# A change to a kernel

A Trainium2 kernel in raw Bass. Each change is traced through the code before it is run; then its result is given, and at the end why.

## The inputs

From the reference program:

~~~python
kernel_name = 'mk_prb_d1_jaxref_r8_8b841f'
~~~

The reference program's inputs, by name, type and shape:

~~~text
L0_attn_x: float32 [4, 1024, 128]
L0_attn_W_in: float32 [128, 128]
L0_attn_Kx: float32 [64, 1, 3]
L0_attn_Kz: float32 [64, 1, 3]
L0_attn_W_xproj: float32 [24, 64]
L0_attn_W_dt: float32 [64, 8]
L0_attn_b_dt: float32 [64]
L0_attn_A_log: float32 [64, 8]
L0_attn_D: float32 [64]
L0_attn_W_out: float32 [128, 128]
L0_ffn_w12: float32 [8, 512, 128]
L0_ffn_w3: float32 [8, 128, 256]
L0_ffn_gate_w: float32 [8, 128]
~~~

## The kernel

This version passes the check below. Parts that the changes do not touch are left out, as marked.

~~~python
from contextlib import ExitStack
import concourse.bass as bass
from concourse import mybir
ALU = mybir.AluOpType
ACT = mybir.ActivationFunctionType
AX_X = mybir.AxisListType.X
F32 = mybir.dt.float32
F32R = mybir.dt.float32r
P = 128
GROUP = 512
TILES = GROUP // P
LN_EPS = 1e-5
CLIP_MIN = 1e-4
# ... lines 14 to 21 stand in the diff
        self.sem, self.per, self.base = sem, per, base
    def at(self, window, done):
        return window * self.per + (self.base + done)
def mixer_moe_kernel(nc, x, w_in_t, conv_taps, wx_bc_t, wx_dt, w_dt_t, b_dt, a_log, d_skip, w_out_y, w_out_yz,
                     w12_t, w3_t, gate_t, select, ident, rank_key, out):
    BATCHES, L, D = x.shape
    GROUPS = L // GROUP
    EXPERTS, H2 = w12_t.shape[1:]
    HB = H2 // 2 // P
    UNITS = EXPERTS
    HALVES = HB
    INNER = w_out_yz.shape[0] // 2
    NJ = a_log.shape[1]
# ... lines 35 to 37 left out
    x_v = x.rearrange("b (g t p) d -> b g p t d", g=GROUPS, p=P)
    out_v = out.rearrange("b (g t p) d -> b g p t d", g=GROUPS, p=P)
    with ExitStack() as ctx:
        def sb(name, shape, dt=F32):
            return ctx.enter_context(nc.sbuf_tensor(name, shape, dt))
        def stage(name, per, base=0):
            return Stage(ctx.enter_context(nc.semaphore(name)), per, base)
        def event(name):
            return ctx.enter_context(nc.semaphore(name))
        w12_f = sb("w12_f", [P, EXPERTS, H2])
        w12_hi = sb("w12_hi", [P, EXPERTS, H2], F32R)
        w12_lo = sb("w12_lo", [P, EXPERTS, H2], F32R)
        w3_sb = sb("w3_sb", [P, EXPERTS, HB, D])
# ... lines 51 to 60 left out
        taps = sb("taps", [P, 3])
# ... lines 62 to 73 left out
        wy_in = sb("wy_in", [P, D])
        wy_neg = sb("wy_neg", [P, D])
        wyz_in = sb("wyz_in", [P, D])
# ... lines 77 to 96 stand in the diff
        score = sb("score", [P, TILES, EXPERTS])
        score2 = sb("score2", [P, TILES, EXPERTS])
# ... lines 99 to 102 left out
        one_hot = [sb(f"one_hot{n}", [P, TILES, EXPERTS]) for n in range(2)]
        margin = sb("margin", [P, TILES])
        lean = sb("lean", [P, TILES])
# ... lines 106 to 111 stand in the diff
        conv = sb("conv", [P, GROUP])
        xz = sb("xz", [P, GROUP])
        xx = sb("xx", [P, GROUP])
        bc = sb("bc", [P, GROUP])
        bc_r = sb("bc_r", [P, GROUP], F32R)
        pre = sb("pre", [INNER, GROUP])
        pre_exp = sb("pre_exp", [INNER, GROUP])
        delta = sb("delta", [P, GROUP])
        decay = [sb(f"decay{j}", [P, GROUP]) for j in range(NJ)]
        bx = [sb(f"bx{j}", [P, GROUP]) for j in range(NJ)]
        state = [[sb(f"state{s}{j}", [P, GROUP]) for j in range(NJ)] for s in range(2)]
        mix = sb("mix", [P, TILES, D])
        h_ps = [ctx.enter_context(nc.psum_tensor(f"h_ps{a}", [P, 2, GROUP], F32)) for a in range(2)]
        y_ps = [ctx.enter_context(nc.psum_tensor(f"y_ps{s}", [P, TILES, D], F32)) for s in range(2)]
        s_ps = [ctx.enter_context(nc.psum_tensor(f"s_ps{s}", [P, GROUP], F32)) for s in range(2)]
# ... lines 127 to 135 stand in the diff
        w12_hi_done = event("w12_hi_done")
        w12_lo_done = event("w12_lo_done")
# ... lines 138 to 143 left out
        bn_done = stage("bn_done", TILES, 2 * TILES)
        rstd_step = stage("rstd_step", RSTD_STEPS, 2 * RSTD_STEPS)
        xn_done = stage("xn_done", TILES, 2 * TILES)
        xt_full = stage("xt_full", 1, 2)
        xt_hi_done = stage("xt_hi_done", 1, 2)
        xt_lo_done = stage("xt_lo_done", 1, 2)
# ... lines 150 to 155 stand in the diff
        silu_done = stage("silu_done", UNITS * HALVES)
        hid_done = stage("hid_done", UNITS * HALVES, 2)
# ... lines 158 to 163 stand in the diff
        proj_full = stage("proj_full", 1)
        bc_tanh_done = stage("bc_tanh_done", 1)
# ... lines 166 to 172 stand in the diff
        bx_done = stage("bx_done", NJ)
        drive_done = stage("drive_done", NJ)
        scan_done = stage("scan_done", NJ)
        c_state_done = stage("c_state_done", NJ)
        state_sum_step = stage("state_sum_step", NJ - 1)
# ... lines 178 to 184 stand in the diff
            return s_ps[(g * len(USES) + USES.index(use)) % 2]
        def first_bank(use):
            return s_ps[FIRST_USES.index(use) % 2]
        def flat(t):
            return t[:, :, :].rearrange("p t d -> p (t d)")
        comb_ps = flat(y_ps[1])
        SMALL = ((id_sb, ident), (win_f, w_in_t), (gate_f, gate_t), (key_sb, rank_key))
        LATE = ((sel_f, select), (taps, conv_taps), (wx_dt_sb, wx_dt), (w_dt_sb, w_dt_t), (b_dt_sb, b_dt),
# ... lines 193 to 223 stand in the diff
                pool.sem_inc(st.sem, st.base)
            for s in range(2):
                pool.sem_inc(out_stored[s], 16)
            pool.sem_inc(xt_moved[0], 32)
            nc.gpsimd.memset(wp[:, :], 0.0).then_inc(consts_set, 1)
            nc.gpsimd.memset(power[:, :], -0.5).then_inc(consts_set, 1)
            nc.gpsimd.memset(quarter[:, :], 0.25).then_inc(consts_set, 1)
# ... lines 231 to 237 stand in the diff
                nc.gpsimd.tensor_tensor(mean_gap[:, :], even[:, :, 1], odd[:, :, 1], ALU.subtract)
# ... lines 239 to 278 stand in the diff
        @block.scalar
        def _(act):
# ... lines 281 to 286 stand in the diff
                if halo:
                    nc.scalar.copy(h_in[0][:, GROUP + 1:GROUP + 2], ps[:, 0:1])
# ... lines 289 to 302 stand in the diff
            act.wait_ge(late_loaded, 16 * len(LATE))
            nc.scalar.copy(sel_r[INNER:P, :, :], sel_f[INNER:P, :, :]).then_inc(sel_done, 1)
# ... lines 305 to 313 left out
            nc.scalar.activation(a_ln[:, :], a_exp[:, :], ACT.Ln, bias=1.0).then_inc(a_act_step, 1)
            nc.scalar.preload_act_table_set("silu_and_others")
            for e in range(1, EXPERTS):
# ... lines 317 to 326 stand in the diff
                    def conv_silu():
                        act.wait_ge(conv_stepped.sem, conv_stepped.at(w, 3))
                        nc.scalar.activation(xz[:, :], conv[:, :], ACT.Silu).then_inc(xz_done.sem, 1)
                        nc.scalar.activation(xx[0:INNER, :], conv[0:INNER, :], ACT.Silu).then_inc(xz_done.sem, 1)
                        nc.scalar.activation(xx[INNER:P, :], conv[0:INNER, :], ACT.Silu).then_inc(xz_done.sem, 1)
# ... lines 332 to 388 stand in the diff
                                                          in1=score[:, :, :], op0=ALU.mult, op1=ALU.add)
                elif n == MARGIN_STEP:
                    last = nc.vector.tensor_tensor(margin[:, :], top[0][:, :], top[1][:, :], ALU.subtract)
                elif n == 13:
                    nc.vector.tensor_tensor(both[:, :, :], one_hot[0][:, :, :], one_hot[1][:, :, :], ALU.add)
                    last = nc.vector.tensor_tensor(apart[:, :, :], one_hot[0][:, :, :], one_hot[1][:, :, :], ALU.subtract)
                elif n == 14:
                    dve.wait_ge(lean_done.sem, lean_done.at(w, 1))
                    last = nc.vector.scalar_tensor_tensor(out=leaned[:, :, :], in0=apart[:, :, :], scalar=0.5,
                                                          in1=wide(lean), op0=ALU.mult, op1=ALU.mult)
# ... lines 399 to 426 stand in the diff
                                           op0=ALU.mult, op1=ALU.max).then_inc(a_dve_step, 1)
            nc.vector.tensor_scalar(wy_neg[:, :], wy_in[:, :], -1.0, None, ALU.mult).then_inc(w_out_done, 1)
            nc.vector.tensor_scalar(wxz[0:INNER, :], wyz_in[0:INNER, :], d_sb[:, 0:1], None, ALU.mult).then_inc(w_out_done, 1)
            nc.vector.tensor_copy(wxz[INNER:P, :], wyz_in[INNER:P, :]).then_inc(w_out_done, 1)
            dve.wait_ge(a_act_step, 2)
            nc.vector.scalar_tensor_tensor(out=a_sum[:, :], in0=a_in[:, :], scalar=0.0, in1=a_ln[:, :],
                                           op0=ALU.max, op1=ALU.add).then_inc(a_dve_step, 1)
            dve.wait_ge(a_dve_step, 2)
            nc.vector.tensor_scalar(a_neg[:, :], a_sum[:, :], A_MIN, -1.0, ALU.add, ALU.mult).then_inc(a_dve_step, 1)
            for e in range(1, EXPERTS):
# ... lines 437 to 449 stand in the diff
                        nc.vector.tensor_tensor(hid[u % 2][a][:, :], h_ps[a][:, 1, :], g_sb[a][:, :], ALU.mult).then_inc(hid_done.sem, 1)
                    def gate(u):
                        dve.wait_ge(y_full.sem, y_full.at(w, u + 1))
                        dve.wait_ge(acc_done.sem, acc_done.at(w, u - 1 if u > 1 else u - 2))
                        if u == 0:
                            dve.wait_ge(gate_stepped.sem, gate_stepped.at(w - 2, GATE_STEPS))
# ... lines 456 to 463 stand in the diff
                                                           in1=conv[:, :], op0=ALU.mult, op1=ALU.add).then_inc(conv_stepped.sem, 1)
                    def keep_pre():
                        dve.wait_ge(proj_full.sem, proj_full.at(w, 1))
# ... lines 467 to 474 stand in the diff
                    def b_times_x(j):
                        dve.wait_ge(bc_full.sem, bc_full.at(w, j + 1))
                        if j == 0:
# ... lines 478 to 488 stand in the diff
                        nc.vector.scalar_tensor_tensor(out=bx[j][:, :], in0=decay[j][:, :], scalar=1.0, in1=bx[j][:, :],
                                                       op0=ALU.subtract, op1=ALU.mult).then_inc(drive_done.sem, 1)
                    def scan(j):
                        dve.wait_ge(drive_done.sem, drive_done.at(w, j + 1))
                        first = 0.0 if g == 0 else state[0][j][:, GROUP - 1:GROUP]
                        nc.vector.tensor_tensor_scan(state[g][j][:, :], decay[j][:, :], bx[j][:, :], first, ALU.mult, ALU.add).then_inc(scan_done.sem, 1)
                    def c_times_state(j):
# ... lines 496 to 553 stand in the diff
                pe.wait_ge(xn_done.sem, xn_done.at(w, TILES))
                for t in range(TILES):
                    last = nc.tensor.transpose(ps[:, t * P:(t + 1) * P], xn[:, t, :], id_sb[:, :])
# ... lines 557 to 561 left out
            def scores(w, hi, lo, ps):
                pe.wait_ge(xt_lo_done.sem, xt_lo_done.at(w, 1))
                for t in range(TILES):
                    c = slice(t * P, (t + 1) * P)
                    last = three_pass(ps[:, t * EXPERTS:(t + 1) * EXPERTS], hi[:, c], lo[:, c],
                                      gate_hi[:, :], gate_lo[:, :])
                last.then_inc(score_full.sem, 1)
            def project_in(w, hi, lo, ps):
                three_pass(ps[:, :], win_hi[:, :], win_lo[:, :], hi[:, :], lo[:, :]).then_inc(h_in_full.sem, 1)
            pe.wait_ge(small_loaded, 16 * len(SMALL))
            transpose_xn(-2, first_bank("xt-2"))
# ... lines 573 to 579 stand in the diff
            project_in(-1, new_hi, new_lo, first_bank("h_in-1"))
            pe.wait_ge(late_loaded, 16 * len(LATE))
# ... lines 582 to 588 stand in the diff
                for g in range(GROUPS):
                    w = i * GROUPS + g
                    def hidden(u, a):
                        if g == 0 and a == 0:
                            pe.wait_ge(w12_lo_done, u + 1)
                        if u == 0 and a == 0:
                            pe.wait_ge(xt_moved[g], 32 * i + 32)
                        pe.wait_ge(hid_done.sem, hid_done.at(w, HALVES * u + a - 1))
                        for part in range(2):
                            c = slice((part * HALVES + a) * P, (part * HALVES + a + 1) * P)
# ... lines 599 to 606 stand in the diff
                            for a in range(HALVES):
                                last = nc.tensor.matmul(y_ps[u % 2][:, t, :], hid[u % 2][a][:, t * P:(t + 1) * P], w3_sb[:, u, a, :],
                                                        start=(a == 0), stop=(a == HALVES - 1))
                        last.then_inc(y_full.sem, 1)
                    def project():
                        pe.wait_ge(xz_done.sem, xz_done.at(w, 1))
                        nc.tensor.matmul(bank(g, "proj")[:, :], wp[:, :], xz[0:INNER, :], start=True, stop=True).then_inc(proj_full.sem, 1)
                    def spread(n):
                        if n == 0:
                            pe.wait_ge(bc_split.sem, bc_split.at(w, 2))
# ... lines 617 to 626 stand in the diff
                            pe.wait_ge(c_state_done.sem, c_state_done.at(w, n - NJ - 1))
                        nc.tensor.matmul(bank(g, f"bc{n}")[:, :], sel_r[INNER:P, n, :], bc_r[INNER:P, :], start=True, stop=True).then_inc(bc_full.sem, 1)
                    def project_out():
                        pe.wait_ge(state_sum_step.sem, state_sum_step.at(w, 3))
                        for t in range(TILES):
                            c = slice(t * P, (t + 1) * P)
                            nc.tensor.matmul(bank(g, "mix")[:, c], bx[0][:, c], wy_neg[:, :], start=True, stop=False)
# ... lines 634 to 666 stand in the diff
def kernel(**inputs):
# ... lines 668 to 678 left out
    experts, d, hidden = w3.shape
    nj = dstate * inner // P
    a_log = arr("L0_attn_A_log").T.reshape(nj, P).T
    taps = np.concatenate([arr("L0_attn_Kx")[:, 0, :], arr("L0_attn_Kz")[:, 0, :]], axis=0)
# ... lines 683 to 715 left out
~~~

## The check

Each version is built for the chip and then run in the instruction-level simulator with its race detector on. The run must end, and the outputs must be finite and agree with the reference within bounds. A version can fail by a data race, a semaphore race, a deadlock, NaN or inf, wrong values, a read of memory that it has not written, or a refusal by the build. The simulator fills memory that was never written with NaN and refuses most reads of bytes that still belong to an earlier tile.

## Change 1, to the kernel above

~~~diff
--- before.py
+++ after.py
@@ -14,8 +14,8 @@
 A_MIN = 1e-4
 PRE_MAX = 20.0
 LOWEST = -3.0e38
-GATE_STEPS = 16
-RSTD_STEPS = 5
+GATE_STEPS = 15
+RSTD_STEPS = 6
 MARGIN_STEP = 8
 class Stage:
     def __init__(self, sem, per, base=0):
@@ -77,20 +77,21 @@
         wxz = sb("wxz", [P, D])
         power = sb("power", [P, TILES])
         quarter = sb("quarter", [P, TILES])
-        x_sb = [sb(f"x_sb{s}", [P, TILES, D]) for s in range(2)]
+        WINDOWS = BATCHES * GROUPS
+        x_sb = sb("x_sb", [P, WINDOWS, TILES, D])
         xt_hi = [sb(f"xt_hi{s}", [P, GROUP], F32R) for s in range(2)]
         xt_lo = [sb(f"xt_lo{s}", [P, GROUP], F32R) for s in range(2)]
         new_hi = sb("new_hi", [P, GROUP], F32R)
         new_lo = sb("new_lo", [P, GROUP], F32R)
         gates = [sb(f"gates{s}", [P, TILES, EXPERTS]) for s in range(2)]
         h_in = [sb(f"h_in{s}", [P, GROUP + 2]) for s in range(2)]
-        acc = [sb(f"acc{s}", [P, TILES, D]) for s in range(2)]
         bn = sb("bn", [P, TILES, 6])
         mean_sum = sb("mean_sum", [P, TILES])
         mean_gap = sb("mean_gap", [P, TILES])
         gap_sq = sb("gap_sq", [P, TILES])
         square_sum = sb("square_sum", [P, TILES])
-        mean = sb("mean", [P, TILES])
+        neg_mean = sb("neg_mean", [P, TILES])
+        shift = sb("shift", [P, TILES])
         var_eps = sb("var_eps", [P, TILES])
         rstd = sb("rstd", [P, TILES])
         xn = sb("xn", [P, TILES, D])
@@ -106,6 +107,7 @@
         both = sb("both", [P, TILES, EXPERTS])
         apart = sb("apart", [P, TILES, EXPERTS])
         leaned = sb("leaned", [P, TILES, EXPERTS])
+        acc = [sb(f"acc{s}", [P, TILES, D]) for s in range(2)]
         g_sb = [sb(f"g_sb{a}", [P, GROUP]) for a in range(2)]
         hid = [[sb(f"hid{s}{a}", [P, GROUP]) for a in range(HALVES)] for s in range(2)]
         gated = [sb(f"gated{s}", [P, TILES, D]) for s in range(2)]
@@ -127,9 +129,9 @@
         small_loaded = event("small_loaded")
         late_loaded = event("late_loaded")
         w12_loaded = [event(f"w12_loaded{e}") for e in range(EXPERTS)]
-        w3_loaded = event("w3_loaded")
+        w3_loaded = [event(f"w3_loaded{e}") for e in range(EXPERTS)]
         xt_moved = [event(f"xt_moved{s}") for s in range(2)]
-        x_loaded = [event(f"x_loaded{s}") for s in range(2)]
+        x_loaded = [event(f"x_loaded{s}") for s in range(3)]
         consts_set = event("consts_set")
         win_hi_done = event("win_hi_done")
         win_lo_done = event("win_lo_done")
@@ -150,6 +152,7 @@
         score_full = stage("score_full", 1, 2)
         h_in_full = stage("h_in_full", 1, 2)
         h_in_done = stage("h_in_done", 1, 2)
+        score_kept = stage("score_kept", 1, 2)
         gate_stepped = stage("gate_stepped", GATE_STEPS, 2 * GATE_STEPS)
         lean_done = stage("lean_done", 1, 2)
         h_full = stage("h_full", UNITS * HALVES, 2)
@@ -158,6 +161,7 @@
         y_full = stage("y_full", UNITS, 2)
         gated_done = stage("gated_done", UNITS, 2)
         acc_done = stage("acc_done", UNITS + 1, 2)
+        acc_loaded = [event(f"acc_loaded{s}") for s in range(2)]
         out_stored = [event(f"out_stored{s}") for s in range(2)]
         conv_stepped = stage("conv_stepped", 3)
         xz_done = stage("xz_done", 3)
@@ -166,7 +170,7 @@
         pre_done = stage("pre_done", 1)
         bc_split = stage("bc_split", 2)
         bc_full = stage("bc_full", 2 * NJ)
-        softplus_step = stage("softplus_step", 3)
+        softplus_step = stage("softplus_step", 2)
         delta_done = stage("delta_done", 1)
         decay_done = stage("decay_done", NJ)
         clip_done = stage("clip_done", NJ)
@@ -178,7 +182,7 @@
         mix_full = stage("mix_full", 1)
         mix_done = stage("mix_done", 1, 1)
         block = ctx.enter_context(nc.Block())
-        USES = (["proj"] + [f"bc{n}" for n in range(NJ)] + ["xt", "score", "h_in"]
+        USES = (["proj", "bc0", "bc1", "xt", "bc2", "bc3", "score", "h_in"]
                 + [f"bc{n}" for n in range(NJ, 2 * NJ)] + ["mix"])
         FIRST_USES = ["xt-2", "score-2", "h_in-2", "xt-1", "score-1", "h_in-1"]
         def bank(g, use):
@@ -193,31 +197,38 @@
                 (a_in, a_log), (d_sb, d_skip), (wy_in, w_out_y), (wyz_in, w_out_yz), (wx_bc_sb, wx_bc_t))
         @block.sync
         def _(sp):
-            sp.dma_start(x_sb[0][:, :, :], x_v[0, 0]).then_inc(x_loaded[0], 16)
+            def load_expert(e):
+                sp.dma_start(w12_f[:, e, :], w12_t[:, e, :]).then_inc(w12_loaded[e], 16)
+                sp.dma_start(w3_sb[:, e, :, :], w3_t[:, e, :, :]).then_inc(w3_loaded[e], 16)
+            sp.dma_start(x_sb[:, 0, :, :], x_v[0, 0]).then_inc(x_loaded[0], 16)
             for dst, src in SMALL:
                 sp.dma_start(dst[:], src).then_inc(small_loaded, 16)
-            sp.dma_start(w12_f[:, 0, :], w12_t[:, 0, :]).then_inc(w12_loaded[0], 16)
+            sp.dma_start(x_sb[:, 1, :, :], x_v[0, 1]).then_inc(x_loaded[1], 16)
+            load_expert(0)
             for dst, src in LATE:
                 sp.dma_start(dst[:], src).then_inc(late_loaded, 16)
-            sp.dma_start(x_sb[1][:, :, :], x_v[0, 1]).then_inc(x_loaded[1], 16)
-            for e in range(1, EXPERTS):
-                sp.dma_start(w12_f[:, e, :], w12_t[:, e, :]).then_inc(w12_loaded[e], 16)
-            sp.dma_start(w3_sb[:, :, :, :], w3_t).then_inc(w3_loaded, 16)
+            load_expert(1)
+            for n in range(GROUPS, WINDOWS):
+                sp.dma_start(x_sb[:, n, :, :], x_v[n // GROUPS, n % GROUPS]).then_inc(x_loaded[2], 16)
+            for e in range(2, EXPERTS):
+                load_expert(e)
             with sp.Fori(0, BATCHES) as i:
                 for g in range(GROUPS):
                     w = i * GROUPS + g
+                    sp.wait_ge(x_loaded[2], 16 * (WINDOWS - GROUPS))
+                    sp.wait_ge(x_loaded[g], 16)
+                    sp.wait_ge(out_stored[g], 16 * i + 16)
+                    sp.dma_start(acc[g][:, :, :], x_sb[:, w, :, :]).then_inc(acc_loaded[g], 16)
                     sp.wait_ge(xt_lo_done.sem, xt_lo_done.at(w - 1, 1))
                     sp.wait_ge(h_full.sem, h_full.at(w, 0))
                     sp.dma_start(xt_hi[1 - g][:, :].bitcast(F32), new_hi[:, :].bitcast(F32)).then_inc(xt_moved[1 - g], 16)
                     sp.dma_start(xt_lo[1 - g][:, :].bitcast(F32), new_lo[:, :].bitcast(F32)).then_inc(xt_moved[1 - g], 16)
-                    sp.wait_ge(acc_done.sem, acc_done.at(w, 1))
-                    sp.dma_start(x_sb[g][:, :, :], x_v[(i + 1) % BATCHES, g]).then_inc(x_loaded[g], 16)
                     sp.wait_ge(acc_done.sem, acc_done.at(w, UNITS + 1))
                     sp.dma_start(out_v[i, g], acc[g][:, :, :]).then_inc(out_stored[g], 16)
             for g in range(GROUPS):
                 sp.wait_ge(out_stored[g], 16 * (BATCHES + 1))
-                sp.wait_ge(x_loaded[g], 16 * (BATCHES + 1))
             sp.wait_ge(xt_moved[0], 32 * (BATCHES + 1))
+            sp.wait_ge(xt_moved[1], 32 * BATCHES)
         @block.gpsimd
         def _(pool):
             for st in (h_full, hid_done, y_full, gated_done, acc_done, mix_done):
@@ -231,7 +242,7 @@
             nc.gpsimd.memset(h_in[0][:, 0:1], 0.0).then_inc(consts_set, 1)
             nc.gpsimd.memset(h_in[1][:, GROUP + 1:GROUP + 2], 0.0).then_inc(consts_set, 1)
             pool.wait_ge(consts_set, 5)
-            def inverse_deviation(w):
+            def inverse_deviation(w, first=False):
                 even, odd = bn[:, :, 0:3], bn[:, :, 3:6]
                 pool.wait_ge(bn_done.sem, bn_done.at(w, TILES))
                 nc.gpsimd.tensor_tensor(mean_sum[:, :], even[:, :, 1], odd[:, :, 1], ALU.add)
@@ -239,40 +250,52 @@
                 nc.gpsimd.tensor_tensor(square_sum[:, :], even[:, :, 2], odd[:, :, 2], ALU.add).then_inc(rstd_step.sem, 1)
                 pool.wait_ge(rstd_step.sem, rstd_step.at(w, 1))
                 nc.gpsimd.tensor_tensor(gap_sq[:, :], mean_gap[:, :], mean_gap[:, :], ALU.mult)
-                nc.gpsimd.tensor_scalar(mean[:, :], mean_sum[:, :], 0.5, 0.0, ALU.mult, ALU.add)
+                nc.gpsimd.tensor_scalar(neg_mean[:, :], mean_sum[:, :], -0.5, 0.0, ALU.mult, ALU.add)
                 nc.gpsimd.tensor_scalar(square_sum[:, :], square_sum[:, :], 1.0 / D, LN_EPS, ALU.mult, ALU.add).then_inc(rstd_step.sem, 1)
                 pool.wait_ge(rstd_step.sem, rstd_step.at(w, 2))
                 nc.gpsimd.tensor_tensor(gap_sq[:, :], gap_sq[:, :], quarter[:, :], ALU.mult).then_inc(rstd_step.sem, 1)
                 pool.wait_ge(rstd_step.sem, rstd_step.at(w, 3))
                 nc.gpsimd.tensor_tensor(var_eps[:, :], square_sum[:, :], gap_sq[:, :], ALU.add).then_inc(rstd_step.sem, 1)
+                if not first:
+                    pool.wait_ge(xn_done.sem, xn_done.at(w - 1, TILES))
                 pool.wait_ge(rstd_step.sem, rstd_step.at(w, 4))
                 nc.gpsimd.tensor_tensor(rstd[:, :], var_eps[:, :], power[:, :], ALU.pow).then_inc(rstd_step.sem, 1)
-            inverse_deviation(-2)
+                pool.wait_ge(rstd_step.sem, rstd_step.at(w, 5))
+                nc.gpsimd.tensor_tensor(shift[:, :], neg_mean[:, :], rstd[:, :], ALU.mult).then_inc(rstd_step.sem, 1)
+            inverse_deviation(-2, True)
             inverse_deviation(-1)
             with pool.Fori(0, BATCHES) as i:
                 for g in range(GROUPS):
                     w = i * GROUPS + g
                     def add_expert(u):
                         pool.wait_ge(gated_done.sem, gated_done.at(w, u + 1))
-                        if u == 0:
-                            pool.wait_ge(out_stored[g], i * 16 + 16)
+                        if u > 0:
+                            pool.wait_ge(acc_done.sem, acc_done.at(w, u))
                         else:
-                            pool.wait_ge(acc_done.sem, acc_done.at(w, u))
-                        nc.gpsimd.tensor_tensor(flat(acc[g]), flat(acc[g] if u else x_sb[g]), flat(gated[u % 2]),
+                            pool.wait_ge(acc_loaded[g], 16 * i + 16)
+                        nc.gpsimd.tensor_tensor(flat(acc[g]), flat(acc[g]), flat(gated[u % 2]),
                                                 ALU.add).then_inc(acc_done.sem, 1)
-                    def sum_pair(p):
-                        pool.wait_ge(c_state_done.sem, c_state_done.at(w, 2 * p + 2))
-                        nc.gpsimd.tensor_tensor(bx[2 * p][:, :], bx[2 * p][:, :], bx[2 * p + 1][:, :],
-                                                ALU.add).then_inc(state_sum_step.sem, 1)
+                    def add_tile(j):
+                        pool.wait_ge(c_state_done.sem, c_state_done.at(w, j + 1))
+                        if j > 1:
+                            pool.wait_ge(state_sum_step.sem, state_sum_step.at(w, j - 1))
+                        nc.gpsimd.tensor_tensor(bx[0][:, :], bx[0][:, :], bx[j][:, :], ALU.add).then_inc(state_sum_step.sem, 1)
+                    def clip_decay(j):
+                        nc.gpsimd.tensor_scalar(decay[j][:, :], decay[j][:, :], CLIP_MIN, 1.0, ALU.max, ALU.min).then_inc(clip_done.sem, 1)
+                    inverse_deviation(w)
                     for u in range(UNITS):
-                        if u == 3:
-                            inverse_deviation(w)
+                        if u == 2:
+                            pool.wait_ge(decay_done.sem, decay_done.at(w, NJ))
                         if u == 6:
-                            sum_pair(0)
-                            sum_pair(1)
-                            pool.wait_ge(state_sum_step.sem, state_sum_step.at(w, 2))
-                            nc.gpsimd.tensor_tensor(bx[0][:, :], bx[0][:, :], bx[2][:, :], ALU.add).then_inc(state_sum_step.sem, 1)
+                            add_tile(1)
+                            add_tile(2)
+                            add_tile(3)
                         add_expert(u)
+                        if u == 2:
+                            clip_decay(0)
+                            clip_decay(1)
+                            clip_decay(2)
+                            clip_decay(3)
                     pool.wait_ge(mix_done.sem, mix_done.at(w, 1))
                     pool.wait_ge(acc_done.sem, acc_done.at(w, UNITS))
                     nc.gpsimd.tensor_tensor(flat(acc[g]), flat(acc[g]), flat(mix), ALU.add).then_inc(acc_done.sem, 1)
@@ -281,6 +304,16 @@
             def keep_xt_hi(w, hi, ps):
                 act.wait_ge(xt_full.sem, xt_full.at(w, 1))
                 nc.scalar.copy(hi[:, :], ps[:, :]).then_inc(xt_hi_done.sem, 1)
+            def normalise(w, x_ap):
+                act.wait_ge(rstd_step.sem, rstd_step.at(w, RSTD_STEPS))
+                for t in range(TILES):
+                    nc.scalar.activation(xn[:, t, :], x_ap[:, t, :], ACT.Identity, bias=shift[:, t:t + 1],
+                                         scale=rstd[:, t:t + 1]).then_inc(xn_done.sem, 1)
+            def keep_scores(w, ps, first=False):
+                act.wait_ge(score_full.sem, score_full.at(w, 1))
+                if not first:
+                    act.wait_ge(gate_stepped.sem, gate_stepped.at(w - 1, GATE_STEPS))
+                nc.scalar.copy(flat(score), ps[:, 0:TILES * EXPERTS]).then_inc(score_kept.sem, 1)
             def keep_h_in(w, slot, ps, halo):
                 act.wait_ge(h_in_full.sem, h_in_full.at(w, 1))
                 last = nc.scalar.copy(h_in[slot][:, 1:GROUP + 1], ps[:, :])
@@ -289,14 +322,17 @@
                     last = nc.scalar.copy(h_in[1][:, 0:1], h_in[0][:, GROUP:GROUP + 1])
                 last.then_inc(h_in_done.sem, 1)
             def lean_to_best(w):
-                act.wait_ge(gate_stepped.sem, gate_stepped.at(w, MARGIN_STEP + 1))
+                act.wait_ge(gate_stepped.sem, gate_stepped.at(w, MARGIN_STEP))
                 nc.scalar.activation(lean[:, :], margin[:, :], ACT.Tanh, scale=0.5).then_inc(lean_done.sem, 1)
+            normalise(-2, x_sb[:, 0])
             keep_xt_hi(-2, xt_hi[0], first_bank("xt-2"))
+            normalise(-1, x_sb[:, 1])
             act.wait_ge(small_loaded, 16 * len(SMALL))
             nc.scalar.copy(win_hi[:, :], win_f[:, :])
             nc.scalar.copy(gate_hi[:, :], gate_f[:, :]).then_inc(win_hi_done, 1)
             act.wait_ge(w12_loaded[0], 16)
             nc.scalar.copy(w12_hi[:, 0, :], w12_f[:, 0, :]).then_inc(w12_hi_done, 1)
+            keep_scores(-2, first_bank("score-2"), True)
             keep_h_in(-2, 0, first_bank("h_in-2"), False)
             keep_xt_hi(-1, new_hi, first_bank("xt-1"))
             keep_h_in(-1, 1, first_bank("h_in-1"), True)
@@ -317,10 +353,18 @@
                 act.wait_ge(w12_loaded[e], 16)
                 nc.scalar.copy(w12_hi[:, e, :], w12_f[:, e, :]).then_inc(w12_hi_done, 1)
             lean_to_best(-2)
+            keep_scores(-1, first_bank("score-1"))
             lean_to_best(-1)
             with act.Fori(0, BATCHES) as i:
                 for g in range(GROUPS):
                     w = i * GROUPS + g
+                    new = ((i + 1) % BATCHES) * GROUPS + g
+                    def first_tap():
+                        act.wait_ge(h_in_done.sem, h_in_done.at(w - 1, 1))
+                        nc.scalar.activation(conv[:, :], h_in[g][:, 0:GROUP], ACT.Copy, scale=taps[:, 0:1]).then_inc(conv_stepped.sem, 1)
+                    def keep_mix():
+                        act.wait_ge(mix_full.sem, mix_full.at(w, 1))
+                        nc.scalar.copy(flat(mix), bank(g, "mix")[:, :]).then_inc(mix_done.sem, 1)
                     def silu(u, a):
                         act.wait_ge(h_full.sem, h_full.at(w, HALVES * u + a + 1))
                         nc.scalar.activation(g_sb[a][:, :], h_ps[a][:, 0, :], ACT.Silu).then_inc(silu_done.sem, 1)
@@ -332,57 +376,55 @@
                     def bc_tanh():
                         act.wait_ge(proj_full.sem, proj_full.at(w, 1))
                         nc.scalar.activation(bc[INNER:P, :], bank(g, "proj")[INNER:P, :], ACT.Tanh).then_inc(bc_tanh_done.sem, 1)
+                        act.wait_ge(bc_tanh_done.sem, bc_tanh_done.at(w, 1))
+                        nc.scalar.copy(bc_r[INNER:P, :], bc[INNER:P, :]).then_inc(bc_split.sem, 1)
                     def softplus():
                         act.wait_ge(pre_done.sem, pre_done.at(w, 1))
                         nc.scalar.activation(pre_exp[:, :], pre[:, :], ACT.Exp).then_inc(softplus_step.sem, 1)
                         act.wait_ge(softplus_step.sem, softplus_step.at(w, 1))
-                        nc.scalar.activation(delta[0:INNER, :], pre_exp[:, :], ACT.Ln, bias=1.0).then_inc(softplus_step.sem, 1)
-                        nc.scalar.activation(delta[INNER:P, :], pre_exp[:, :], ACT.Ln, bias=1.0).then_inc(softplus_step.sem, 1)
+                        nc.scalar.activation(pre_exp[:, :], pre_exp[:, :], ACT.Ln, bias=1.0).then_inc(softplus_step.sem, 1)
                     def decay_exp():
                         act.wait_ge(delta_done.sem, delta_done.at(w, 1))
                         for j in range(NJ):
                             nc.scalar.activation(decay[j][:, :], delta[:, :], ACT.Exp, scale=a_neg[:, j:j + 1]).then_inc(decay_done.sem, 1)
+                    first_tap()
                     for u in range(UNITS):
                         silu(u, 0)
                         if u == 0:
                             conv_silu()
                         silu(u, 1)
+                        if u == 0:
+                            normalise(w, x_sb[:, new])
                         if u == 1:
                             bc_tanh()
                         if u == 2:
                             nc.scalar.preload_act_table_set("natural_log_exp_and_others")
                             softplus()
+                            act.wait_ge(xt_moved[1 - g], 32 * (i + 1 + g))
+                            keep_xt_hi(w, new_hi, bank(g, "xt"))
                             decay_exp()
                             nc.scalar.preload_act_table_set("silu_and_others")
-                        if u == 4:
-                            act.wait_ge(xt_moved[1 - g], 32 * (i + 1 + g))
-                            keep_xt_hi(w, new_hi, bank(g, "xt"))
-                        if u == 5:
+                        if u == 3:
+                            keep_scores(w, bank(g, "score"))
                             keep_h_in(w, g, bank(g, "h_in"), g == 1)
-                        if u == 7:
+                        if u == 6:
                             lean_to_best(w)
+                    keep_mix()
         @block.vector
         def _(dve):
-            def statistics(w, slot, loads):
-                dve.wait_ge(x_loaded[slot], loads * 16)
+            def statistics(w, x_ap):
                 for t in range(TILES):
-                    nc.vector.bn_stats(bn[:, t, :], x_sb[slot][:, t, :]).then_inc(bn_done.sem, 1)
-            def normalise(w, slot):
-                dve.wait_ge(rstd_step.sem, rstd_step.at(w, RSTD_STEPS))
-                for t in range(TILES):
-                    nc.vector.tensor_scalar(xn[:, t, :], x_sb[slot][:, t, :], mean[:, t:t + 1], rstd[:, t:t + 1],
-                                            ALU.subtract, ALU.mult).then_inc(xn_done.sem, 1)
+                    nc.vector.bn_stats(bn[:, t, :], x_ap[:, t, :]).then_inc(bn_done.sem, 1)
             def keep_xt_lo(w, hi, lo, ps):
                 dve.wait_ge(xt_hi_done.sem, xt_hi_done.at(w, 1))
                 nc.vector.tensor_tensor(lo[:, :], ps[:, :], hi[:, :].bitcast(F32), ALU.subtract).then_inc(xt_lo_done.sem, 1)
             def wide(t):
                 return t[:, :].unsqueeze(2).to_broadcast([P, TILES, EXPERTS])
-            def gate_step(w, slot, ps, n):
-                if n == 0:
-                    dve.wait_ge(score_full.sem, score_full.at(w, 1))
-                    last = nc.vector.tensor_copy(flat(score), ps[:, 0:TILES * EXPERTS])
+            def gate_step(w, slot, n):
+                if n == 1:
+                    dve.wait_ge(score_kept.sem, score_kept.at(w, 1))
                 else:
-                    dve.wait_ge(gate_stepped.sem, gate_stepped.at(w, n))
+                    dve.wait_ge(gate_stepped.sem, gate_stepped.at(w, n - 1))
                 k, from_, m = (0, score, n - 1) if n < 6 else (1, score2, n - 7 if n < 9 else n - 8)
                 if n == 6:
                     last = nc.vector.scalar_tensor_tensor(out=score2[:, :, :], in0=one_hot[0][:, :, :], scalar=LOWEST,
@@ -399,28 +441,28 @@
                 elif n == 15:
                     last = nc.vector.scalar_tensor_tensor(out=gates[slot][:, :, :], in0=both[:, :, :], scalar=0.5,
                                                           in1=leaned[:, :, :], op0=ALU.mult, op1=ALU.add)
-                elif n > 0 and m == 0:
+                elif m == 0:
                     last = nc.vector.tensor_reduce(top[k][:, :], from_[:, :, :], AX_X, ALU.max)
-                elif n > 0 and m == 1:
+                elif m == 1:
                     last = nc.vector.tensor_tensor(hit[k][:, :, :], from_[:, :, :], wide(top[k]), ALU.is_equal)
-                elif n > 0 and m == 2:
+                elif m == 2:
                     last = nc.vector.tensor_tensor(keyed[k][:, :, :], hit[k][:, :, :], key_sb[:, :, :], ALU.mult)
-                elif n > 0 and m == 3:
+                elif m == 3:
                     last = nc.vector.tensor_reduce(key_max[k][:, :], keyed[k][:, :, :], AX_X, ALU.max)
-                elif n > 0 and m == 4:
+                elif m == 4:
                     last = nc.vector.tensor_tensor(one_hot[k][:, :, :], keyed[k][:, :, :], wide(key_max[k]), ALU.is_equal)
                 last.then_inc(gate_stepped.sem, 1)
-            statistics(-2, 0, 1)
-            normalise(-2, 0)
+            dve.wait_ge(x_loaded[0], 16)
+            statistics(-2, x_sb[:, 0])
+            dve.wait_ge(x_loaded[1], 16)
+            dve.wait_ge(rstd_step.sem, 1)
+            statistics(-1, x_sb[:, 1])
             keep_xt_lo(-2, xt_hi[0], xt_lo[0], first_bank("xt-2"))
             dve.wait_ge(win_hi_done, 1)
             nc.vector.tensor_tensor(win_lo[:, :], win_f[:, :], win_hi[:, :].bitcast(F32), ALU.subtract)
             nc.vector.tensor_tensor(gate_lo[:, :], gate_f[:, :], gate_hi[:, :].bitcast(F32), ALU.subtract).then_inc(win_lo_done, 1)
             dve.wait_ge(w12_hi_done, 1)
             nc.vector.tensor_tensor(w12_lo[:, 0, :], w12_f[:, 0, :], w12_hi[:, 0, :].bitcast(F32), ALU.subtract).then_inc(w12_lo_done, 1)
-            statistics(-1, 1, 1)
-            normalise(-1, 1)
-            gate_step(-2, 0, first_bank("score-2"), 0)
             keep_xt_lo(-1, new_hi, new_lo, first_bank("xt-1"))
             dve.wait_ge(late_loaded, 16 * len(LATE))
             nc.vector.scalar_tensor_tensor(out=a_abs[:, :], in0=a_in[:, :], scalar=-1.0, in1=a_in[:, :],
@@ -437,13 +479,14 @@
                 dve.wait_ge(w12_hi_done, e + 1)
                 nc.vector.tensor_tensor(w12_lo[:, e, :], w12_f[:, e, :], w12_hi[:, e, :].bitcast(F32), ALU.subtract).then_inc(w12_lo_done, 1)
                 for n in range(2 * e - 1, 2 * e + 1):
-                    gate_step(-2, 0, None, n)
-            gate_step(-2, 0, None, 15)
-            for n in range(GATE_STEPS):
-                gate_step(-1, 1, first_bank("score-1"), n)
+                    gate_step(-2, 0, n)
+            gate_step(-2, 0, GATE_STEPS)
+            for n in range(1, GATE_STEPS + 1):
+                gate_step(-1, 1, n)
             with dve.Fori(0, BATCHES) as i:
                 for g in range(GROUPS):
                     w = i * GROUPS + g
+                    new = ((i + 1) % BATCHES) * GROUPS + g
                     def product(u, a):
                         dve.wait_ge(silu_done.sem, silu_done.at(w, HALVES * u + a + 1))
                         dve.wait_ge(y_full.sem, y_full.at(w, u - 1))
@@ -456,8 +499,6 @@
                         nc.vector.tensor_tensor(gated[u % 2][:, :, :], y_ps[u % 2][:, :, :],
                                                 gates[g][:, :, u].unsqueeze(2).to_broadcast([P, TILES, D]), ALU.mult).then_inc(gated_done.sem, 1)
                     def convolve():
-                        dve.wait_ge(h_in_done.sem, h_in_done.at(w - 1, 1))
-                        nc.vector.tensor_scalar(conv[:, :], h_in[g][:, 0:GROUP], taps[:, 0:1], None, ALU.mult).then_inc(conv_stepped.sem, 1)
                         for k in range(1, 3):
                             dve.wait_ge(conv_stepped.sem, conv_stepped.at(w, k))
                             nc.vector.scalar_tensor_tensor(out=conv[:, :], in0=h_in[g][:, k:k + GROUP], scalar=taps[:, k:k + 1],
@@ -467,8 +508,6 @@
                         nc.vector.tensor_scalar(pre[:, :], bank(g, "proj")[0:INNER, :], b_dt_sb[:, 0:1], PRE_MAX,
                                                 ALU.add, ALU.min).then_inc(pre_done.sem, 1)
                     def split_bc():
-                        dve.wait_ge(bc_tanh_done.sem, bc_tanh_done.at(w, 1))
-                        nc.vector.tensor_copy(bc_r[INNER:P, :], bc[INNER:P, :]).then_inc(bc_split.sem, 1)
                         dve.wait_ge(bc_split.sem, bc_split.at(w, 1))
                         nc.vector.tensor_tensor(bc_r[INNER + 32:P, :], bc[INNER + 32:P, :], bc_r[INNER + 32:P, :].bitcast(F32),
                                                 ALU.subtract).then_inc(bc_split.sem, 1)
@@ -478,11 +517,9 @@
                             dve.wait_ge(xz_done.sem, xz_done.at(w, 3))
                         nc.vector.tensor_tensor(bx[j][:, :], bank(g, f"bc{j}")[:, :], xx[:, :], ALU.mult).then_inc(bx_done.sem, 1)
                     def clip_delta():
-                        dve.wait_ge(softplus_step.sem, softplus_step.at(w, 3))
-                        nc.vector.tensor_scalar(delta[:, :], delta[:, :], CLIP_MIN, 1.0, ALU.max, ALU.min).then_inc(delta_done.sem, 1)
-                    def clip_decay(j):
-                        dve.wait_ge(decay_done.sem, decay_done.at(w, j + 1))
-                        nc.vector.tensor_scalar(decay[j][:, :], decay[j][:, :], CLIP_MIN, 1.0, ALU.max, ALU.min).then_inc(clip_done.sem, 1)
+                        dve.wait_ge(softplus_step.sem, softplus_step.at(w, 2))
+                        nc.vector.tensor_scalar(delta[0:INNER, :], pre_exp[:, :], CLIP_MIN, 1.0, ALU.max, ALU.min)
+                        nc.vector.tensor_scalar(delta[INNER:P, :], pre_exp[:, :], CLIP_MIN, 1.0, ALU.max, ALU.min).then_inc(delta_done.sem, 1)
                     def negative_drive(j):
                         dve.wait_ge(clip_done.sem, clip_done.at(w, j + 1))
                         dve.wait_ge(bx_done.sem, bx_done.at(w, j + 1))
@@ -496,58 +533,60 @@
                         dve.wait_ge(bc_full.sem, bc_full.at(w, NJ + j + 1))
                         dve.wait_ge(scan_done.sem, scan_done.at(w, j + 1))
                         nc.vector.tensor_tensor(bx[j][:, :], bank(g, f"bc{NJ + j}")[:, :], state[g][j][:, :], ALU.mult).then_inc(c_state_done.sem, 1)
-                    def keep_mix():
-                        dve.wait_ge(mix_full.sem, mix_full.at(w, 1))
-                        nc.vector.tensor_copy(flat(mix), bank(g, "mix")[:, :]).then_inc(mix_done.sem, 1)
                     def new_gate(first, end):
                         for n in range(first, end):
-                            gate_step(w, g, bank(g, "score"), n)
+                            gate_step(w, g, n)
                     convolve()
+                    dve.wait_ge(x_loaded[2], 16 * (WINDOWS - GROUPS))
+                    statistics(w, x_sb[:, new])
                     for u in range(UNITS):
+                        if u == 3:
+                            keep_xt_lo(w, new_hi, new_lo, bank(g, "xt"))
+                            b_times_x(2)
+                            gate(2)
+                            b_times_x(3)
                         product(u, 0)
                         if u == 2:
                             b_times_x(0)
+                        if u == 4:
+                            negative_drive(0)
+                        if u == 5:
+                            scan(1)
+                        if u == 6:
+                            c_times_state(0)
+                        if u == 7:
+                            c_times_state(3)
+                        product(u, 1)
+                        if u == 1:
+                            keep_pre()
+                        if u == 2:
+                            b_times_x(1)
+                        if u == 4:
+                            scan(0)
+                        if u == 5:
+                            negative_drive(2)
                         if u == 6:
                             c_times_state(1)
-                        product(u, 1)
-                        if u == 2:
-                            b_times_x(1)
-                        if u > 0:
+                        if u in (1, 2, 4, 5, 6, 7):
                             gate(u - 1)
                         if u == 1:
-                            keep_pre()
                             split_bc()
                         if u == 2:
                             clip_delta()
-                            b_times_x(2)
-                            b_times_x(3)
-                            statistics(w, g, i + 2)
-                        if u == 3:
-                            for j in range(NJ):
-                                clip_decay(j)
-                            normalise(w, g)
-                            negative_drive(0)
+                        if u == 4:
                             negative_drive(1)
-                        if u == 4:
-                            scan(0)
-                            keep_xt_lo(w, new_hi, new_lo, bank(g, "xt"))
-                            scan(1)
-                            negative_drive(2)
+                            new_gate(1, 4)
                         if u == 5:
-                            new_gate(0, 1)
+                            scan(2)
                             negative_drive(3)
-                            c_times_state(0)
-                            scan(2)
                             scan(3)
                         if u == 6:
                             c_times_state(2)
-                            c_times_state(3)
-                            new_gate(1, 8)
+                            new_gate(4, 9)
                         if u == 7:
-                            new_gate(8, 14)
-                            keep_mix()
+                            new_gate(9, 14)
                     gate(UNITS - 1)
-                    new_gate(14, GATE_STEPS)
+                    new_gate(14, GATE_STEPS + 1)
         @block.tensor
         def _(pe):
             def transpose_xn(w, ps):
@@ -573,7 +612,7 @@
             pe.wait_ge(win_lo_done, 1)
             scores(-2, xt_hi[0], xt_lo[0], first_bank("score-2"))
             project_in(-2, xt_hi[0], xt_lo[0], first_bank("h_in-2"))
-            pe.wait_ge(gate_stepped.sem, gate_stepped.at(-2, 1))
+            pe.wait_ge(score_kept.sem, score_kept.at(-2, 1))
             transpose_xn(-1, first_bank("xt-1"))
             pe.wait_ge(h_in_done.sem, h_in_done.at(-2, 1))
             scores(-1, new_hi, new_lo, first_bank("score-1"))
@@ -582,7 +621,7 @@
             nc.tensor.matmul(comb_ps[0:INNER, 0:INNER], wx_dt_sb[:, :], w_dt_sb[:, :], start=True, stop=True).then_inc(w_comb_full, 1)
             pe.wait_ge(wp_done, 1)
             pe.wait_ge(h_in_done.sem, h_in_done.at(-1, 1))
-            pe.wait_ge(gate_stepped.sem, gate_stepped.at(-1, 1))
+            pe.wait_ge(score_kept.sem, score_kept.at(-1, 1))
             pe.wait_ge(sel_done, 1)
             pe.wait_ge(w_out_done, 3)
             with pe.Fori(0, BATCHES) as i:
@@ -599,8 +638,8 @@
                             last = three_pass(h_ps[a][:, part, :], w12_hi[:, u, c], w12_lo[:, u, c], xt_hi[g][:, :], xt_lo[g][:, :])
                         last.then_inc(h_full.sem, 1)
                     def expert_out(u):
-                        if g == 0 and u == 0:
-                            pe.wait_ge(w3_loaded, 16)
+                        if g == 0:
+                            pe.wait_ge(w3_loaded[u], 16)
                         pe.wait_ge(hid_done.sem, hid_done.at(w, HALVES * (u + 1)))
                         pe.wait_ge(gated_done.sem, gated_done.at(w, u - 1))
                         for t in range(TILES):
@@ -617,10 +656,12 @@
                             pe.wait_ge(mix_done.sem, mix_done.at(w - 1, 1))
                         elif n == 1:
                             pe.wait_ge(pre_done.sem, pre_done.at(w, 1))
-                        elif n < NJ:
-                            pe.wait_ge(bx_done.sem, bx_done.at(w, n - 1))
+                        elif n == 2:
+                            pe.wait_ge(bx_done.sem, bx_done.at(w, 2))
+                        elif n == 3:
+                            pe.wait_ge(xt_lo_done.sem, xt_lo_done.at(w, 1))
                         elif n == NJ:
-                            pe.wait_ge(gate_stepped.sem, gate_stepped.at(w, 1))
+                            pe.wait_ge(score_kept.sem, score_kept.at(w, 1))
                         elif n == NJ + 1:
                             pe.wait_ge(h_in_done.sem, h_in_done.at(w, 1))
                         else:
@@ -634,33 +675,35 @@
                             last = nc.tensor.matmul(bank(g, "mix")[:, c], xz[:, c], wxz[:, :], start=False, stop=True)
                         last.then_inc(mix_full.sem, 1)
                     for u in range(UNITS):
-                        if u == 4:
-                            pe.wait_ge(bx_done.sem, bx_done.at(w, NJ - 1))
+                        if u == 3:
+                            pe.wait_ge(bx_done.sem, bx_done.at(w, 1))
                             transpose_xn(w, bank(g, "xt"))
-                        if u == 5:
-                            pe.wait_ge(bx_done.sem, bx_done.at(w, NJ))
-                            scores(w, new_hi, new_lo, bank(g, "score"))
-                            project_in(w, new_hi, new_lo, bank(g, "h_in"))
                         hidden(u, 0)
                         if u == 1:
                             project()
+                        if u == 2:
+                            spread(0)
+                        if u == 6:
+                            spread(NJ + 1)
+                        if u == 7:
+                            spread(NJ + 3)
+                        hidden(u, 1)
+                        if u == 2:
+                            spread(1)
+                        if u == 3:
+                            spread(2)
+                        if u > 0:
+                            expert_out(u - 1)
+                        if u == 3:
+                            spread(3)
+                            pe.wait_ge(bx_done.sem, bx_done.at(w, 3))
+                            scores(w, new_hi, new_lo, bank(g, "score"))
+                            pe.wait_ge(bx_done.sem, bx_done.at(w, 4))
+                            project_in(w, new_hi, new_lo, bank(g, "h_in"))
+                        if u == 5:
+                            spread(NJ)
                         if u == 6:
                             spread(NJ + 2)
-                        hidden(u, 1)
-                        if u == 2:
-                            spread(2)
-                        if u == 6:
-                            spread(NJ + 3)
-                        if u > 0:
-                            expert_out(u - 1)
-                        if u == 1:
-                            spread(0)
-                            spread(1)
-                        if u == 2:
-                            spread(3)
-                        if u == 5:
-                            spread(NJ)
-                            spread(NJ + 1)
                         if u == 7:
                             project_out()
                     expert_out(UNITS - 1)
~~~

### Trace

1. Hunks in order.
 - GATE_STEPS 16→15, RSTD_STEPS 5→6.
 - `x_sb` becomes one buffer of WINDOWS slots. `mean` becomes `neg_mean` plus `shift`, and `acc` moves.
 - `w3_loaded` per expert; `x_loaded` has three events; `score_kept` and `acc_loaded` are new; `softplus_step` 3→2.
 - USES is reordered over the two `s_ps` banks.
 - SP loads everything up front and copies `x_sb` to `acc[g]`.
 - Pool gains `shift`, `add_tile` and `clip_decay`, and runs `inverse_deviation(w)` first.
 - ACT gains `normalise`, `keep_scores`, `first_tap`, `keep_mix` and the `bc_r` copy.
 - DVE loses those and is reordered, with gate steps 1..15. PE is reordered with new waits.

2. Space and shapes. `u == 7`, two halves and `add_tile(3)` give 8 experts, HALVES=2, NJ=4. `x_sb` takes WINDOWS·TILES·D·4 bytes. `BATCHES, L, D = x.shape` is printed and `L0_attn_x` is [4, 1024, 128], so with two groups there are eight windows. With D=128 a window costs 2 KiB. The other printed buffers come to roughly 150 to 160 KiB against about 208 usable, which leaves room for some twenty windows.

3. Statistics at start-up. Does `statistics(-1)` overwrite `bn` while Pool reads window -2? `dve.wait_ge(rstd_step.sem, 1)` is at(-2,1) = -12+12+1 = 1, carried by the last of the three `bn` readers. In the loop, DVE passes conv_stepped(w,1) from ACT. ACT issues it after `normalise(w - 1)`, which waited for rstd_step(w-1,6). That is ordered for w=0, a middle w and the last.

4. Pool chain: increments are step 1, step 2, gap_sq, var_eps, rstd, shift = 6. `neg_mean` is rewritten only after at(w,1), which counts the previous shift. `rstd` and `shift` are rewritten after xn_done.at(w-1,4); for -1 this is 4, met by normalise(-2). The value x·rstd − mean·rstd equals the old one.

5. `xn` overwrite: normalise(-1) follows `keep_xt_hi(-2)`, which waits for xt_full. In the loop, normalise(w) follows keep_xt_hi(w-1) on ACT, so the transposes have read `xn`. The x bytes for `new` are covered by DVE's x_loaded[2] wait of 16·(WINDOWS-2), the exact total, passed on through bn_done and rstd_step. Wrapping to slots 0 and 1 reads data that DVE waited for at start-up.

6. `acc`. SP waits for out_stored[g] ≥ 16i+16 (the initial 16 comes from Pool) and for the x loads, then copies slot w. Pool waits for acc_loaded[g] ≥ 16i+16, with one DMA per i. SP finished acc_done(w-1,9) before that, so the copy does not depend on window w. Final waits: xt_moved[0] has 32+32B and xt_moved[1] has 32B, both matching.

7. Gate numbering. Step n increments to n. n=1 waits for score_kept; n≥2 waits for n-1. n=7 gives m=0, n=8 is the margin, n=9..12 give m=1..4, and 13, 14, 15 are explicit. Lean waits for 8, which is margin complete. `score` is overwritten only after gate_stepped(w-1,15). Start-up calls 1..14 come from e=1..7, then 15. ACT reaches lean(-2) after all `w12_hi` copies, so DVE step 14 is served; keep_scores(-1) then waits for 15, and DVE step 1 of window -1 waits for it. No cycle.

8. Banks, g=0: proj0 bc0:1 bc1:0 xt1 bc2:0 bc3:1 score0 h_in1 bc4:0 bc5:1 bc6:0 bc7:1 mix0. There are thirteen uses, so g=1 flips.
 - bc0 waits for mix_done(w-1).
 - bc1 waits for pre_done, and the tanh reader is covered by bc_split 2.
 - xt waits for bx 1, bc2 for bx 2, bc3 for xt_lo_done.
 - score waits for bx 3 and h_in for bx 4.
 - bc4 waits for score_kept, bc5 for h_in_done, and bc6 and bc7 for c_state 1 and 2.
 - mix waits for state_sum 3, which implies c_state 4.
 - proj of the next window uses bc7's bank, already consumed by the same wait.
 
 ACT and DVE both read proj, but on disjoint partition halves. The Trainium skill (PSUM page) makes only the same bank and quadrant collide; INNER on a quadrant boundary is needed, and `INNER + 32` slices agree with 64.

9. Cycle at u=3: DVE wants bc2 before product(3,0). PE's spread(2) follows hidden(3,1), which waits for hid_done 6 = product(2,1), already done. keep_xt_lo before it needs ACT keep_xt_hi. That needs xt_full, which needs bx 1 and xn_done. It also needs xt_moved, issued after acc_done(w-1,9). gate(2) needs expert_out(2): hid_done 6 and gated_done 1, both met. bc3 needs xt_lo_done, which precedes it. ACT's decay_exp needs clip_delta, at DVE u=2. Closed.

10. Later units: Pool u=2 waits for decay_done 4, then clips after gate(2). DVE's first user of a clip is u=4, and gate(3) needs only acc_done 2. Pool u=6 waits for c_state 4 before add_expert(6). DVE reaches c_times_state(3) in u=7 having needed gate(5) with acc_done 4; gate(6) needs 5 and gate(7) needs 6, supplied by experts 0..5. spread(7) needs c_state 2, already given in u=6. ACT's lean in u=6 needs steps 4..8, which follow c_times_state(2); bc6 is issued at PE u=6, so nothing waits on silu(7). Closed.

11. Moved SBUF writes.
 - `conv`: ACT's first tap follows its conv_stepped(w-1,3) wait. DVE steps wait for 1 then 2, and the silus for 3.
 - `h_in[g]` is rewritten at ACT u=3, after conv_stepped 3 proves DVE read it. `taps` is covered by ACT's late_loaded wait.
 - `bc_r`: ACT waits for proj_full(w), after PE's last spread of w-1. DVE's subtraction waits for bc_split 1.
 - `delta` is rewritten after softplus_step 2, which ACT issues after the old decay_exp. Its second write carries the increment behind the first on one FIFO queue.
 - `mix`: is Pool still reading the old one when ACT writes? mix_full(w) follows state_sum 3 from Pool, later in Pool's order than that add. The adds are in place, and Pool's next window waits on acc_done counts that include it.
 - `bx[0]`: add_tile chains through state_sum 1, 2, 3 = NJ-1, and PE reads after 3.

12. Operands. ACT Identity takes `[P,1]` scale and bias, and the Trainium skill (ScalarE page) allows per-partition pointers. Copy with a pointer scale and an immediate bias fits the same form. Pool touches only SBUF. `w3_loaded[u]` is waited on before each expert in g=0. `x_sb[:, new]` uses a loop-variable index on ACT and DVE within bounds. Whether the builder handles it cannot be read here; symbolic `% BATCHES` was already used in a DMA.

13. Weighing: no fault met. The riskiest new access is ACT's write of `mix`, closed by `pe.wait_ge(state_sum_step.sem, state_sum_step.at(w, 3))` behind mix_full. Close behind is the `bn` overwrite, closed by the first-tap chain. Remaining doubt is space and the dynamic index. The forecast is a pass.

Verdict before the run: it passes the check (chance of passing: 84 in 100).

### Result

The version passed the check.

## Why change 1 passed

A near version failed with a data race:

~~~text
RaceCondition: Single-core race (core 0)
WRITE(rstd) without proper synchronization with prior op READ(rstd) which is Activation instruction #1, but this WRITE is only synchronized with Activation instructions through #0.
Prior Instruction I-480 : ACT Activation wait:S[rstd_step]>=6 out=[dt.float32@xn_set:[[512, 128], [1, 128]]] in=[dt.float32@x_sb_set:[[4096, 128], [1, 128]], dt.float32@shift_set:[[4, 128], [1, 1]], dt.float32@rstd_set:[[4, 128], [1, 1]], 0] func=ActivationFunctionType.Identity  update:S[xn_done]++1
[cut]
~~~

From that version to this one:

~~~diff
--- before.py
+++ after.py
@@ -243,5 +243,5 @@
             nc.gpsimd.memset(h_in[1][:, GROUP + 1:GROUP + 2], 0.0).then_inc(consts_set, 1)
             pool.wait_ge(consts_set, 5)
-            def inverse_deviation(w):
+            def inverse_deviation(w, first=False):
                 even, odd = bn[:, :, 0:3], bn[:, :, 3:6]
                 pool.wait_ge(bn_done.sem, bn_done.at(w, TILES))
@@ -257,9 +257,11 @@
                 pool.wait_ge(rstd_step.sem, rstd_step.at(w, 3))
                 nc.gpsimd.tensor_tensor(var_eps[:, :], square_sum[:, :], gap_sq[:, :], ALU.add).then_inc(rstd_step.sem, 1)
+                if not first:
+                    pool.wait_ge(xn_done.sem, xn_done.at(w - 1, TILES))
                 pool.wait_ge(rstd_step.sem, rstd_step.at(w, 4))
                 nc.gpsimd.tensor_tensor(rstd[:, :], var_eps[:, :], power[:, :], ALU.pow).then_inc(rstd_step.sem, 1)
                 pool.wait_ge(rstd_step.sem, rstd_step.at(w, 5))
                 nc.gpsimd.tensor_tensor(shift[:, :], neg_mean[:, :], rstd[:, :], ALU.mult).then_inc(rstd_step.sem, 1)
-            inverse_deviation(-2)
+            inverse_deviation(-2, True)
             inverse_deviation(-1)
             with pool.Fori(0, BATCHES) as i:
~~~

The weak place is start-up. `rstd` and `shift` are single buffers that ACT now reads in `normalise`, while Pool prepares window -1 straight after window -2. For window -1, Pool's `bn_done` wait leads back to DVE, which waited for x and `rstd_step` 1. Neither shows that ACT has finished reading. The guard is `pool.wait_ge(xn_done.sem, xn_done.at(w - 1, TILES))`: for w = -1 it waits for -8 + 8 + 4 = 4, all four activations of `normalise(-2)`. `inverse_deviation(-2, True)` skips it, having no earlier reader.

The near version lacks that wait. Its message names WRITE(rstd) against the ACT read I-480, whose `rstd_step>=6` is at(-2, 6) = -12 + 12 + 6, so the read is in `normalise(-2)`. The write is likely the `pow` of window -1, since the message does not print its instruction. In the loop, `first_tap` follows the previous `normalise` on ACT and DVE's `statistics` follows `conv_stepped`, which already orders `bn_done` behind those reads. `shift` had the same exposure at start-up; no printed run reports it. The rule, an ordering needed from the last read to the next write, comes from the message.

On a chip. No chip run of this version is shown, and a pass in the simulator leaves that open.

The trace in hindsight. The forecast was right. Step 4 decided it: "`rstd` and `shift` are rewritten after xn_done.at(w-1,4); for -1 this is 4". Step 13 ranked `mix` and `bn` as riskiest, but the near run points to `rstd`, which step 4 had closed.

Step 10 is false in "gate(3) needs only acc_done 2": `gate` also waits for `y_full` 4. The order still closes, because expert_out(3) needs hid_done 8 and gated_done 2.

Step 2 rested on an estimate with left-out buffers, and step 12 left the dynamic index open. The pass settles both for the build and simulator. The near message's `x_sb` stride of 4096 elements means 16 KiB, eight windows if D is 128.

To carry over. When readers of a single-buffered statistic move to another engine, check that its next writer waits for those reads, above all in the start-up windows, where the loop's ordering chain does not yet exist.
